# A change to a kernel

A Trainium2 kernel in raw Bass. Each change is traced through the code before it is run; then its result is given, and at the end why.

## The kernel

This version passes the check below.

~~~python
from contextlib import ExitStack
import concourse.bass as bass
from concourse import mybir
F32 = mybir.dt.float32
F32R = mybir.dt.float32r
BF16 = mybir.dt.bfloat16
I32 = mybir.dt.int32
U32 = mybir.dt.uint32
ALU = mybir.AluOpType
ACT = mybir.ActivationFunctionType
P = 128
LOG_P = 7
GROUP = 4
TILES = 2
FPB = 4
UNIT = 8
RING = 3
BUFS = 4
STAGE = 8 * P
TABLED = [6, 7, 8, 9, 20, 21, 22]
def feature_order(nemb):
    return [0] + [1 + f for f in range(nemb) if f not in TABLED] + [1 + f for f in TABLED]
def dlrm_tower(nc, dense, ids, tables, w1, w2, b2, w3, out):
    B = dense.shape[0]
    NEMB = len(tables)
    NF = NEMB + 1
    order = feature_order(NEMB)
    NT = len(TABLED)
    NG = NF - NT
    H1, H2 = w1.shape[2], w2.shape[1]
    PASSES = B // (P * TILES)
    NS = P * TILES
    TG = -(-NG // FPB)
    UNITS = P // (GROUP * UNIT)
    SHIFTS = (NF - 1) // 2
    ZC = 3
    ZR = NF * SHIFTS // ZC
    C1, O1, O2 = ZC + 1, H1 // P, H2 // P
    QS = NS // GROUP
    GT = P // GROUP
    TC = STAGE // P
    ROWS = [tables[f].shape[0] for f in TABLED]
    ids_t = ids.rearrange("(t p) f -> t p f", p=P)
    dense_t = dense.rearrange("(t p) d -> t p d", p=P)
    out_row = out.rearrange("b a -> a b")
    LAST = [("l1", 0), ("l1", 1), ("l2",), ("l3",)]
    LAG = 2
    TURN0, TURN1 = ([("turn", k, g) for g in range(TG)] for k in range(TILES))
    LOOKS = [("look", t) for t in range(NT)]
    FILLS = {
        "first": LOOKS + TURN0 + TURN1,
        "second": TURN0 + LOOKS + TURN1,
        "steady": TURN0 + LOOKS[:BUFS] + LAST[0:1] + LOOKS[BUFS:] + TURN1 + LAST[1:],
        "last": TURN0 + LOOKS + TURN1 + LAST,
    }
    assert len(FILLS["steady"]) % RING == 0
    def kind_of(i):
        return {0: "first", 1: "second", PASSES - 1: "last"}.get(i, "steady") if isinstance(i, int) else "steady"
    def fill_number(i, what):
        if isinstance(i, int) and i < LAG:
            return len(FILLS["first"]) * i + FILLS[kind_of(i)].index(what)
        before = len(FILLS["first"]) * LAG
        if isinstance(i, int) and i >= PASSES:
            return before + len(FILLS["steady"]) * (PASSES - LAG) + len(LAST) * (i - PASSES) + LAST.index(what)
        return (i - LAG) * len(FILLS["steady"]) + before + FILLS[kind_of(i)].index(what)
    def bank(i, what):
        if isinstance(i, int):
            return fill_number(i, what) % RING
        return (len(FILLS["first"]) * LAG + FILLS["steady"].index(what)) % RING
    with ExitStack() as ctx:
        def sb(name, shape, dt=F32):
            return ctx.enter_context(nc.sbuf_tensor(name, shape, dt))
        def psum(name, shape):
            return ctx.enter_context(nc.psum_tensor(name, shape, F32))
        def sem(name):
            return ctx.enter_context(nc.semaphore(name))
        idx = sb("idx", [P, TILES, NEMB], I32)
        emb = sb("emb", [P, TILES, NG, P])
        xt = sb("xt", [P, TILES, P, NF])
        ident = sb("ident", [P, P])
        row_of_int = sb("row_of_int", [P, TC], I32)
        row_of = sb("row_of", [P, TC])
        pick = sb("pick", [2 * NT, NT], BF16)
        ids_turned = sb("ids_turned", [2 * NT, B], BF16)
        table = sb("table", [P, NT, 2, TC, P], F32R)
        onehot = sb("onehot", [P, BUFS, TC, NS], F32R)
        zb = sb("zb", [P, GROUP * NF, QS])
        zs = sb("zs", [P, C1, NS])
        zs_hi = sb("zs_hi", [P, C1, NS], F32R)
        zs_lo = sb("zs_lo", [P, C1, NS], F32R)
        w1_hi = sb("w1_hi", [P, C1, H1], F32R)
        w1_lo = sb("w1_lo", [P, C1, H1], F32R)
        w2_hi = sb("w2_hi", [P, O1, H2], F32R)
        w2_lo = sb("w2_lo", [P, O1, H2], F32R)
        w3s = sb("w3s", [P, O2])
        b2s = sb("b2s", [P, O2])
        h1_hi = sb("h1_hi", [P, O1, NS], F32R)
        h1_lo = sb("h1_lo", [P, O1, NS], F32R)
        h2 = sb("h2", [P, O2, NS])
        yrow = h2[0:1, 0, :]
        ring = [psum(f"ring{r}", [P, 512]) for r in range(RING)]
        idb = psum("idb", [P, 2, NS])
        zps = [psum(f"zps{e}", [P, UNIT, P]) for e in range(2)]
        bounce = nc.dram_tensor("bounce", (GROUP, NF + 1, NF + SHIFTS, QS), F32, kind="Internal").ap()
        flat_zb = zb[:, :, :].rearrange("p m s -> p (m s)")
        IN_ZB = GROUP * NF * QS // STAGE
        stage = [zs[:, :, :].rearrange("p c s -> p (c s)")]
        stage += [flat_zb[:, x * STAGE:(x + 1) * STAGE] for x in range(IN_ZB)]
        NB_T = B // P
        ids_all = flat_zb[:, IN_ZB * STAGE:IN_ZB * STAGE + NB_T * NEMB].bitcast(I32).rearrange(
            "p (t f) -> p t f", f=NEMB)
        halves_int = h2[:, 0, 0:NB_T * 2 * NT].bitcast(I32).rearrange("p (t h) -> p t h", h=2 * NT)
        halves = h2[:, 1, 0:NB_T * 2 * NT].rearrange("p (t h) -> p t h", h=2 * NT)
        WPC = STAGE // H1
        PIECES = [("table", t) for t in range(NT)] + [("w2", 0)] + [("w1", c) for c in range(0, C1, WPC)]
        STAGE_OF = [n % len(stage) for n in range(len(PIECES))]
        def piece_before(n):
            return max([x for x in range(n) if STAGE_OF[x] == STAGE_OF[n]], default=None)
        consts_zero = sem("consts_zero")
        consts_made = sem("consts_made")
        stage_zero = sem("stage_zero")
        stage_loaded = [sem(f"stage_loaded{h}") for h in range(len(stage))]
        piece_hi = sem("piece_hi")
        piece_lo = sem("piece_lo")
        small_loaded = sem("small_loaded")
        ids_loaded = sem("ids_loaded")
        halves_step = sem("halves_step")
        ids_turned_full = sem("ids_turned_full")
        ids_turned_taken = sem("ids_turned_taken")
        bias_step = sem("bias_step")
        idx_ready = [sem(f"idx_ready{k}") for k in range(TILES)]
        dense_ready = [sem(f"dense_ready{k}") for k in range(TILES)]
        tile_opened = sem("tile_opened")
        gathered = [[sem(f"gathered{k}_{g}") for g in range(TG)] for k in range(TILES)]
        ring_full = sem("ring_full")
        ring_taken = sem("ring_taken")
        idb_opened = sem("idb_opened")
        idb_full = sem("idb_full")
        onehot_made = sem("onehot_made")
        z_full = [sem(f"z_full{e}") for e in range(2)]
        z_taken = [sem(f"z_taken{e}") for e in range(2)]
        sp_passed = sem("sp_passed")
        bounce_written = sem("bounce_written")
        bounce_read = sem("bounce_read")
        pool_written = sem("pool_written")
        pool_read = sem("pool_read")
        dense_placed = sem("dense_placed")
        zs_hi_made = sem("zs_hi_made")
        zs_lo_made = sem("zs_lo_made")
        h1_hi_made = sem("h1_hi_made")
        h1_lo_made = sem("h1_lo_made")
        h1_opened = sem("h1_opened")
        yrow_free = sem("yrow_free")
        def i_is(i, n):
            return isinstance(i, int) and i == n
        READ = []
        for shift in range(1, SHIFTS + 1):
            at = (shift - 1) * NF
            cuts = sorted({0, NF} | {c * ZR - at for c in range(ZC) if 0 < c * ZR - at < NF})
            READ += [(shift, a, b, (at + a) % ZR, (at + a) // ZR) for a, b in zip(cuts, cuts[1:])]
        READS = len(READ)
        WRITE = [(j, 0, NF) for j in range(GROUP)] + [(j, NF, NF + SHIFTS) for j in range(GROUP)]
        WRITES = len(WRITE)
        POOL_WRITES, POOL_READS = 2, 4
        def written_before(i):
            return 16 * (WRITES * i - (POOL_WRITES if i_is(i, PASSES) else 0))
        def read_before(i):
            return 16 * (READS * i - (POOL_READS if i_is(i, PASSES) else 0))
        def write_bounce(eng, writes, done):
            for j, m0, m1 in writes:
                eng.dma_start(bounce[j, 0:NF, m0:m1, :], zb[j * NF:(j + 1) * NF, j * NF:j * NF + m1 - m0, :]
                              ).then_inc(done, 16)
        def read_bounce(eng, reads, done):
            flat = bounce.rearrange("j n m s -> j (n m s)")
            step = (NF + SHIFTS + 1) * QS
            for shift, n0, n1, row, chunk in reads:
                diagonal = flat[:, shift * QS:shift * QS + NF * step].rearrange("j (n x) -> n j x", x=step)
                eng.dma_start(zs[row:row + n1 - n0, chunk, :].rearrange("n (j s) -> n j s", s=QS),
                              diagonal[n0:n1, :, 0:QS]).then_inc(done, 16)
        def turned(g):
            return range(g * FPB, min(NG, (g + 1) * FPB))
        PAIR_FILLS = -(-NT // 2)
        ZU = TILES * UNITS // 2
        def last_before(t):
            return max(x for x in range(NT) if x % BUFS == t % BUFS)
        block = ctx.enter_context(nc.Block())
        @block.sync
        def _(sp):
            def load_tile(i, k):
                t = TILES * i + k
                sp.dma_start(idx[:, k, :], ids_t[bass.ds(t, 1), :, :].rearrange("a p f -> p (a f)")
                             ).then_inc(idx_ready[k], 16)
                sp.dma_start(emb[:, k, 0, :], dense_t[bass.ds(t, 1), :, :].rearrange("a p d -> p (a d)")
                             ).then_inc(dense_ready[k], 16)
            for k in range(TILES):
                load_tile(0, k)
            sp.dma_start(ids_all, ids.rearrange("(t p) f -> p t f", p=P)).then_inc(ids_loaded, 16)
            sp.wait_ge(stage_zero, len(stage))
            for n, (kind, x) in enumerate(PIECES):
                if piece_before(n) is not None:
                    sp.wait_ge(piece_lo, piece_before(n) + 1)
                loaded, to = stage_loaded[STAGE_OF[n]], stage[STAGE_OF[n]]
                if kind == "table":
                    full = ROWS[x] // P
                    view = to.rearrange("p (c d) -> p c d", d=P)
                    sp.dma_start(view[:, 0:full, :], tables[TABLED[x]][0:full * P, :].rearrange("(c p) d -> p c d", p=P)
                                 ).then_inc(loaded, 16)
                    if ROWS[x] > full * P:
                        sp.dma_start(view[0:ROWS[x] - full * P, full, :], tables[TABLED[x]][full * P:ROWS[x], :]
                                     ).then_inc(loaded, 16)
                elif kind == "w2":
                    sp.dma_start(to.rearrange("p (c o) -> p c o", o=H2), w2.rearrange("(c p) o -> p c o", p=P)
                                 ).then_inc(loaded, 16)
                else:
                    sp.dma_start(to.rearrange("p (c o) -> p c o", o=H1), w1[:, x:x + WPC, :]
                                 ).then_inc(loaded, 16)
            sp.dma_start(w3s[:], w3).then_inc(small_loaded, 16)
            sp.dma_start(b2s[:], b2).then_inc(small_loaded, 16)
            def bounce_out(i, writes):
                for e in range(2):
                    sp.wait_ge(z_taken[e], ZU * i + ZU)
                    sp.sem_inc(sp_passed, 1)
                if not (isinstance(i, int) and i == 0):
                    sp.wait_ge(bounce_read, 16 * READS * i)
                    sp.sem_inc(sp_passed, 1)
                write_bounce(sp, writes, bounce_written)
            def bounce_in(i, reads):
                sp.wait_ge(bounce_written, written_before(i + 1))
                sp.sem_inc(sp_passed, 1)
                if i_is(i, PASSES - 1):
                    sp.wait_ge(pool_written, 16 * POOL_WRITES)
                if isinstance(i, int) and i == 0:
                    sp.wait_ge(bias_step, 1)
                else:
                    sp.wait_ge(zs_lo_made, i)
                read_bounce(sp, reads, bounce_read)
            def next_tile(i, k):
                sp.wait_ge(ring_full, fill_number(i, ("turn", k, TG - 1)) + 1)
                sp.sem_inc(sp_passed, 1)
                load_tile(i + 1, k)
            def one_pass(i):
                bounce_out(i - 1, WRITE)
                next_tile(i, 0)
                bounce_in(i - 1, READ)
                next_tile(i, 1)
            next_tile(0, 0)
            next_tile(0, 1)
            one_pass(1)
            with sp.Fori(LAG, PASSES - 1) as i:
                one_pass(i)
            bounce_out(PASSES - 2, WRITE)
            bounce_in(PASSES - 2, READ)
            bounce_out(PASSES - 1, WRITE[:-POOL_WRITES])
            bounce_in(PASSES - 1, READ[:-POOL_READS])
            sp.wait_ge(bounce_read, read_before(PASSES))
            sp.wait_ge(pool_read, 16 * POOL_READS)
        def piece_dmas(kind, x):
            return 2 if kind == "table" and ROWS[x] % P else 1
        def piece_loaded(n):
            return 16 * sum(piece_dmas(*PIECES[x]) for x in range(n + 1) if STAGE_OF[x] == STAGE_OF[n])
        def piece_split(kind, x):
            if kind == "table":
                return [table[:, x, h, :, :].rearrange("p c d -> p (c d)") for h in range(2)]
            if kind == "w2":
                return [w[:, :, :].rearrange("p c o -> p (c o)") for w in (w2_hi, w2_lo)]
            return [w[:, x:x + WPC, :].rearrange("p c o -> p (c o)") for w in (w1_hi, w1_lo)]
        @block.gpsimd
        def _(pool):
            def gather_tile(i, k):
                pool.wait_ge(idx_ready[k], 16 * i + 16)
                pool.sem_inc(tile_opened, 1)
                for g in range(TG):
                    for x in turned(g):
                        if x == 0:
                            continue
                        f = order[x] - 1
                        pool.indirect_dma_start(
                            emb[:, k, x, :], None, tables[f],
                            bass.IndirectOffsetOnAxis(ap=idx[:, k, f:f + 1].bitcast(U32), axis=0),
                        ).then_inc(gathered[k][g], 16)
            nc.gpsimd.memset(ident[:], 0.0).then_inc(consts_zero, 1)
            nc.gpsimd.memset(pick[:], 0.0).then_inc(consts_zero, 1)
            nc.gpsimd.iota(row_of_int[:], pattern=[[P, TC]], base=0, channel_multiplier=1).then_inc(consts_made, 1)
            pool.wait_ge(consts_zero, 2)
            nc.gpsimd.affine_select(out=ident[:], in_=ident[:], compare_op=ALU.not_equal, fill=1.0, base=0,
                                    pattern=[[-1, P]], channel_multiplier=1).then_inc(consts_made, 1)
            nc.gpsimd.affine_select(out=pick[:], in_=pick[:], compare_op=ALU.not_equal, fill=float(P), base=0,
                                    pattern=[[-1, NT]], channel_multiplier=1).then_inc(consts_zero, 1)
            pool.wait_ge(consts_zero, 3)
            nc.gpsimd.affine_select(out=pick[:], in_=pick[:], compare_op=ALU.not_equal, fill=1.0, base=-NT,
                                    pattern=[[-1, NT]], channel_multiplier=1).then_inc(consts_made, 1)
            for k in range(TILES):
                gather_tile(0, k)
            with pool.Fori(1, PASSES) as i:
                for k in range(TILES):
                    gather_tile(i, k)
            for e in range(2):
                pool.wait_ge(z_taken[e], ZU * PASSES)
            pool.wait_ge(bounce_read, 16 * READS * (PASSES - 1))
            write_bounce(pool, WRITE[-POOL_WRITES:], pool_written)
            pool.wait_ge(bounce_written, written_before(PASSES))
            pool.wait_ge(pool_written, 16 * POOL_WRITES)
            pool.wait_ge(zs_lo_made, PASSES - 1)
            read_bounce(pool, READ[-POOL_READS:], pool_read)
        def take_z(eng, copy, e, i, k, u):
            if k == 0 and u == e and not (isinstance(i, int) and i == 0):
                eng.wait_ge(bounce_written, 16 * WRITES * i)
            eng.wait_ge(z_full[e], ZU * i + (k * UNITS + u) // 2 + 1)
            s0 = k * GT + u * UNIT
            last = copy(zb[0:GROUP * NF, :, s0:s0 + UNIT],
                        zps[e][0:GROUP * NF, :, 0:GROUP * NF].rearrange("p g m -> p m g"))
            last.then_inc(z_taken[e], 1)
        @block.vector
        def _(dve):
            def make_onehot(i, t):
                dve.wait_ge(idb_full, PAIR_FILLS * i + t // 2 + 1)
                if t >= BUFS:
                    dve.wait_ge(ring_full, fill_number(i, ("look", t - BUFS)) + 1)
                elif not (isinstance(i, int) and i == 0):
                    dve.wait_ge(ring_full, fill_number(i - 1, ("look", last_before(t))) + 1)
                nc.vector.tensor_tensor(
                    onehot[:, t % BUFS, :, :],
                    idb[:, t % 2, :].unsqueeze(1).to_broadcast([P, TC, NS]),
                    row_of[:].unsqueeze(2).to_broadcast([P, TC, NS]),
                    ALU.is_equal).then_inc(onehot_made, 1)
            def split_h1(i, x):
                n = 2 * (i - LAG) + x + 1
                dve.wait_ge(h1_hi_made, n)
                nc.vector.scalar_tensor_tensor(
                    out=h1_lo[:, 2 * x:2 * x + 2, :].rearrange("p o s -> p (o s)"), in0=ring[bank(i, ("l1", x))][:],
                    scalar=0.0, in1=h1_hi[:, 2 * x:2 * x + 2, :].rearrange("p o s -> p (o s)").bitcast(F32),
                    op0=ALU.max, op1=ALU.subtract).then_inc(h1_lo_made, 1)
            def place_dense(i):
                dve.wait_ge(ring_taken, fill_number(i, ("turn", 1, TG - 1)) + 1)
                if not i_is(i, 0):
                    dve.wait_ge(zs_lo_made, i)
                for k in range(TILES):
                    nc.vector.tensor_copy(zs[:, ZC, :].rearrange("p (j k g) -> p k j g", j=GROUP, k=TILES)[:, k],
                                          xt[:, k, :, 0].rearrange("p (g j) -> p j g", j=GROUP)
                                          ).then_inc(dense_placed, 1)
            def split_zs(i):
                dve.wait_ge(zs_hi_made, i)
                nc.vector.tensor_tensor(zs_lo[:], zs[:], zs_hi[:].bitcast(F32), ALU.subtract).then_inc(zs_lo_made, 1)
            def piece_to_lo(n):
                hi, lo = piece_split(*PIECES[n])
                dve.wait_ge(piece_hi, n + 1)
                nc.vector.tensor_tensor(lo, stage[STAGE_OF[n]], hi.bitcast(F32), ALU.subtract).then_inc(piece_lo, 1)
            def one_pass(i, mlp, last):
                for t in range(BUFS, NT):
                    make_onehot(i, t)
                    if i_is(i, 0) and NT + t - BUFS < len(PIECES):
                        piece_to_lo(NT + t - BUFS)
                if i_is(i, 0):
                    dve.wait_ge(piece_lo, len(PIECES))
                    nc.vector.memset(zs[:], 1.0).then_inc(bias_step, 1)
                    dve.wait_ge(bias_step, 1)
                if not last:
                    if mlp:
                        split_h1(i, 0)
                    make_onehot(i + 1, 0)
                    make_onehot(i + 1, 1)
                take_z(dve, nc.vector.tensor_copy, 0, i, 0, 0)
                if not last:
                    make_onehot(i + 1, 2)
                    if mlp:
                        split_h1(i, 1)
                take_z(dve, nc.vector.tensor_copy, 0, i, 0, 2)
                if not last:
                    make_onehot(i + 1, 3)
                    if not i_is(i, 0):
                        split_zs(i)
                    place_dense(i)
                take_z(dve, nc.vector.tensor_copy, 0, i, 1, 0)
                take_z(dve, nc.vector.tensor_copy, 0, i, 1, 2)
                if last:
                    split_h1(i, 0)
                    split_h1(i, 1)
                    split_zs(i)
                    place_dense(i)
            for piece in stage:
                nc.vector.memset(piece[:, min(ROWS) // P * P:], 0.0).then_inc(stage_zero, 1)
            dve.wait_ge(ids_loaded, 16)
            for n, f in enumerate(TABLED):
                nc.vector.tensor_scalar(halves_int[:, :, n], ids_all[:, :, f], LOG_P, None,
                                        ALU.logical_shift_right).then_inc(halves_step, 1)
                nc.vector.tensor_scalar(halves_int[:, :, NT + n], ids_all[:, :, f], P - 1, None,
                                        ALU.bitwise_and).then_inc(halves_step, 1)
            dve.wait_ge(halves_step, 2 * NT)
            nc.vector.tensor_copy(halves, halves_int).then_inc(halves_step, 1)
            dve.wait_ge(consts_made, 3)
            nc.vector.tensor_copy(row_of[:], row_of_int[:]).then_inc(halves_step, 1)
            dve.wait_ge(halves_step, 2 * NT + 2)
            for n in range(NT):
                piece_to_lo(n)
                if n == 0 or n % 2 == 1:
                    make_onehot(0, (n + 1) // 2)
            one_pass(0, mlp=False, last=False)
            one_pass(1, mlp=False, last=False)
            with dve.Fori(LAG, PASSES - 1) as i:
                one_pass(i, mlp=True, last=False)
            one_pass(PASSES - 1, mlp=True, last=True)
            for x in range(2):
                split_h1(PASSES, x)
            split_zs(PASSES)
            for x in range(2):
                split_h1(PASSES + 1, x)
        @block.scalar
        def _(act):
            def take_turn(i, k, g):
                what = ("turn", k, g)
                fs = turned(g)
                act.wait_ge(ring_full, fill_number(i, what) + 1)
                if g == 0 and not i_is(i, 0):
                    act.wait_ge(dense_placed, TILES * i)
                nc.scalar.copy(xt[:, k, :, fs[0]:fs[-1] + 1],
                               ring[bank(i, what)][:, 0:len(fs) * P].rearrange("p (f s) -> p s f", f=len(fs))
                               ).then_inc(ring_taken, 1)
            def take_turns(i, k):
                for g in range(TG):
                    take_turn(i, k, g)
            def take_look(i, t):
                what = ("look", t)
                act.wait_ge(ring_full, fill_number(i, what) + 1)
                nc.scalar.copy(xt[:, :, :, NG + t], ring[bank(i, what)][:, 0:NS].rearrange("p (k s) -> p k s", k=TILES)
                               ).then_inc(ring_taken, 1)
            def take_l1(i, x):
                what = ("l1", x)
                act.wait_ge(ring_full, fill_number(i, what) + 1)
                nc.scalar.activation(h1_hi[:, 2 * x:2 * x + 2, :].rearrange("p o s -> p (o s)"),
                                     ring[bank(i, what)][:], ACT.Relu).then_inc(h1_hi_made, 1)
                act.wait_ge(h1_lo_made, 2 * (i - LAG) + x + 1)
                act.sem_inc(ring_taken, 1)
            def take_l2(i):
                what = ("l2",)
                act.wait_ge(ring_full, fill_number(i, what) + 1)
                act.wait_ge(yrow_free, 16 * (i - LAG) + 16)
                for o in range(O2):
                    last = nc.scalar.activation(h2[:, o, :], ring[bank(i, what)][:, o * NS:(o + 1) * NS], ACT.Relu,
                                                bias=b2s[:, o:o + 1])
                last.then_inc(ring_taken, 1)
            def take_l3(i):
                what = ("l3",)
                act.wait_ge(ring_full, fill_number(i, what) + 1)
                n = i - LAG
                nc.scalar.copy(yrow.rearrange("o (k g j) -> o j k g", k=TILES, j=GROUP),
                               ring[bank(i, what)][0:1, 0:NS].rearrange("o (j k g) -> o j k g", k=TILES, j=GROUP)
                               ).then_inc(ring_taken, 1)
                act.wait_ge(ring_taken, fill_number(i, what) + 1)
                act.dma_start(out_row[:, bass.ds(NS * n, NS)], yrow).then_inc(yrow_free, 16)
            def split_zs(i):
                act.wait_ge(bounce_read, read_before(i))
                if i_is(i, PASSES):
                    act.wait_ge(pool_read, 16 * POOL_READS)
                act.wait_ge(dense_placed, TILES * i)
                nc.scalar.copy(zs_hi[:], zs[:]).then_inc(zs_hi_made, 1)
            def piece_to_hi(n):
                act.wait_ge(stage_loaded[STAGE_OF[n]], piece_loaded(n))
                nc.scalar.copy(piece_split(*PIECES[n])[0], stage[STAGE_OF[n]]).then_inc(piece_hi, 1)
            def take_mlp(i, what):
                if what[0] == "l1":
                    take_l1(i, what[1])
                elif what[0] == "l2":
                    take_l2(i)
                else:
                    take_l3(i)
            def one_pass(i, mlp, last=False):
                if not i_is(i, 0):
                    take_turns(i, 0)
                for t in range(NT):
                    take_look(i, t)
                    if mlp and not last and t == BUFS - 1:
                        take_l1(i, 0)
                    if i_is(i, 0) and NT + t < len(PIECES):
                        piece_to_hi(NT + t)
                if i_is(i, 0):
                    take_turns(i, 0)
                if not last:
                    take_turns(i, 1)
                if i_is(i, 0):
                    act.wait_ge(bias_step, 1)
                take_z(act, nc.scalar.copy, 1, i, 0, 1)
                if mlp and not last:
                    take_l1(i, 1)
                take_z(act, nc.scalar.copy, 1, i, 0, 3)
                if last:
                    take_turns(i, 1)
                elif not i_is(i, 0):
                    split_zs(i)
                if mlp and not last:
                    take_l2(i)
                take_z(act, nc.scalar.copy, 1, i, 1, 1)
                if mlp and not last:
                    take_l3(i)
                take_z(act, nc.scalar.copy, 1, i, 1, 3)
                if last:
                    take_l1(i, 0)
                    take_l1(i, 1)
                    split_zs(i)
                    take_l2(i)
                    take_l3(i)
            for e in range(2):
                w = UNIT * P
                act.wait_ge(ids_turned_full, e + 1)
                nc.scalar.copy(ids_turned[:, e * w:(e + 1) * w], zps[e][0:2 * NT, :, :].rearrange("p t s -> p (t s)")
                               ).then_inc(ids_turned_taken, 1)
                if e == 0:
                    piece_to_hi(0)
                    piece_to_hi(1)
            for n in range(2, NT):
                piece_to_hi(n)
            act.sem_inc(yrow_free, 16)
            one_pass(0, mlp=False)
            one_pass(1, mlp=False)
            act.wait_ge(small_loaded, 32)
            with act.Fori(LAG, PASSES - 1) as i:
                one_pass(i, mlp=True)
            one_pass(PASSES - 1, mlp=True, last=True)
            for what in LAST:
                take_mlp(PASSES, what)
            split_zs(PASSES)
            for what in LAST:
                take_mlp(PASSES + 1, what)
            act.wait_ge(yrow_free, 16 * PASSES + 16)
        @block.tensor
        def _(pe):
            def open_bank(i, what):
                n = fill_number(i, what)
                if not isinstance(n, int) or n >= RING:
                    pe.wait_ge(ring_taken, n - RING + 1)
                return ring[bank(i, what)]
            def turn(i, k, g):
                ps = open_bank(i, ("turn", k, g))
                n = len([x for x in turned(g) if x > 0])
                pe.wait_ge(gathered[k][g], 16 * n * i + 16 * n)
                if g == 0:
                    pe.wait_ge(dense_ready[k], 16 * i + 16)
                for x, f in enumerate(turned(g)):
                    last = nc.tensor.transpose(ps[:, x * P:(x + 1) * P], emb[:, k, f, :], ident[:])
                last.then_inc(ring_full, 1)
            def broadcast_ids(i, pair):
                done = NT * i + 2 * pair
                if not isinstance(done, int) or done > 0:
                    pe.wait_ge(onehot_made, done)
                    pe.sem_inc(idb_opened, 1)
                for t in range(2 * pair, min(NT, 2 * pair + 2)):
                    last = nc.tensor.matmul(idb[:, t % 2, :], pick[:, t:t + 1].to_broadcast([2 * NT, P]), ids_turned[:, bass.ds(i * NS, NS)],
                                            start=True, stop=True)
                last.then_inc(idb_full, 1)
            def look_up(i, t):
                ps = open_bank(i, ("look", t))
                pe.wait_ge(onehot_made, NT * i + t + 1)
                for c in range(TC):
                    kk = min(P, ROWS[t] - c * P)
                    for h in range(2):
                        last = nc.tensor.matmul(ps[:, 0:NS], table[0:kk, t, h, c, :], onehot[0:kk, t % BUFS, c, :],
                                                start=(c == 0 and h == 0), stop=(c == TC - 1 and h == 1))
                last.then_inc(ring_full, 1)
            def products(i, k, u):
                e, nth = u % 2, (k * UNITS + u) // 2
                if not (isinstance(i, int) and i == 0 and nth == 0):
                    pe.wait_ge(z_taken[e], ZU * i + nth)
                for g in range(UNIT):
                    s = (u * UNIT + g) * GROUP
                    last = nc.tensor.matmul(
                        zps[e][0:GROUP * NF, g, 0:GROUP * NF], xt[:, k, s:s + GROUP, :].rearrange("p s f -> p (s f)"),
                        xt[:, k, s:s + GROUP, :].rearrange("p s f -> p (s f)"), start=True, stop=True)
                last.then_inc(z_full[e], 1)
            def split_product(ps, w_hi, w_lo, x_hi, x_lo, first, last_one):
                nc.tensor.matmul(ps, w_hi, x_hi, start=first, stop=False)
                nc.tensor.matmul(ps, w_hi, x_lo, start=False, stop=False)
                return nc.tensor.matmul(ps, w_lo, x_hi, start=False, stop=last_one)
            def layer1(i, x):
                ps = open_bank(i, ("l1", x))
                pe.wait_ge(zs_lo_made, i - LAG + 1)
                for o in range(2 * x, 2 * x + 2):
                    for c in range(C1):
                        kk = ZR + 1 if c == 0 else ZR if c < ZC else P
                        cols = slice(o * P, (o + 1) * P)
                        last = split_product(ps[:, (o % 2) * NS:(o % 2 + 1) * NS], w1_hi[0:kk, c, cols],
                                             w1_lo[0:kk, c, cols], zs_hi[0:kk, c, :], zs_lo[0:kk, c, :],
                                             c == 0, c == C1 - 1)
                last.then_inc(ring_full, 1)
            def layer2(i):
                ps = open_bank(i, ("l2",))
                for o in range(O2):
                    for c in range(O1):
                        if o == 0 and c % 2 == 0:
                            pe.wait_ge(h1_lo_made, 2 * (i - LAG) + c // 2 + 1)
                            pe.sem_inc(h1_opened, 1)
                        cols = slice(o * P, (o + 1) * P)
                        last = split_product(ps[:, o * NS:(o + 1) * NS], w2_hi[:, c, cols], w2_lo[:, c, cols],
                                             h1_hi[:, c, :], h1_lo[:, c, :], c == 0, c == O1 - 1)
                last.then_inc(ring_full, 1)
            def layer3(i):
                ps = open_bank(i, ("l3",))
                pe.wait_ge(ring_taken, fill_number(i, ("l2",)) + 1)
                for c in range(O2):
                    last = nc.tensor.matmul(ps[0:1, 0:NS], w3s[:, c:c + 1], h2[:, c, :],
                                            start=(c == 0), stop=(c == O2 - 1))
                last.then_inc(ring_full, 1)
            def layer(i, what):
                if what[0] == "l1":
                    layer1(i, what[1])
                elif what[0] == "l2":
                    layer2(i)
                else:
                    layer3(i)
            def one_pass(i, mlp, last):
                if not i_is(i, 0):
                    for g in range(TG):
                        turn(i, 0, g)
                for t in range(NT):
                    look_up(i, t)
                    if i_is(i, 0) and t % 2 == 0 and t + 2 < NT:
                        broadcast_ids(i, t // 2 + 1)
                    if not i_is(i, 0) and t % 2 == 1 and BUFS - 1 <= t < NT - 3:
                        broadcast_ids(i, (t + 3) // 2)
                    if mlp and not last and t == BUFS - 1:
                        layer(i, ("l1", 0))
                if not last:
                    broadcast_ids(i + 1, 0)
                if i_is(i, 0):
                    for g in range(TG):
                        turn(i, 0, g)
                if not last:
                    for g in range(TG):
                        turn(i, 1, g)
                pe.wait_ge(ring_taken, fill_number(i, (("turn", 0, TG - 1) if i_is(i, 0) else ("look", NT - 1))) + 1)
                products(i, 0, 0)
                products(i, 0, 1)
                if not last:
                    broadcast_ids(i + 1, 1)
                if mlp and not last:
                    layer(i, ("l1", 1))
                products(i, 0, 2)
                products(i, 0, 3)
                if mlp and not last:
                    layer(i, ("l2",))
                if last:
                    for g in range(TG):
                        turn(i, 1, g)
                pe.wait_ge(ring_taken, fill_number(i, ("turn", 1, TG - 1)) + 1)
                products(i, 1, 0)
                products(i, 1, 1)
                if not last:
                    broadcast_ids(i + 1, 2)
                    if mlp:
                        layer(i, ("l3",))
                products(i, 1, 2)
                products(i, 1, 3)
                if last:
                    for what in LAST:
                        layer(i, what)
            pe.wait_ge(consts_made, 3)
            pe.wait_ge(halves_step, 2 * NT + 2)
            for e in range(2):
                for t in range(UNIT):
                    last = nc.tensor.transpose(zps[e][0:2 * NT, t, :], halves[:, e * UNIT + t, :], ident[:])
                last.then_inc(ids_turned_full, 1)
                if e == 0:
                    pe.wait_ge(ids_turned_taken, 1)
                    broadcast_ids(0, 0)
            pe.wait_ge(ids_turned_taken, 2)
            one_pass(0, mlp=False, last=False)
            one_pass(1, mlp=False, last=False)
            with pe.Fori(LAG, PASSES - 1) as i:
                one_pass(i, mlp=True, last=False)
            one_pass(PASSES - 1, mlp=True, last=True)
            for i in (PASSES, PASSES + 1):
                for what in LAST:
                    layer(i, what)
def kernel(**inputs):
    import numpy as np
    import concourse.bacc as bacc
    from concourse.bass_utils import run_bass_kernel_spmd
    nc = bacc.Bacc("TRN2", target_bir_lowering=False, num_devices=1, dynamic_dma_scratch_size=8192)
    arrays = {}
    def dram(name, a):
        arrays[name] = np.ascontiguousarray(a)
        return nc.dram_tensor(name, arrays[name].shape, mybir.dt.from_np(arrays[name].dtype),
                              kind="ExternalInput").ap()
    ids = inputs["ids"]
    n = ids.shape[1] + 1
    order = feature_order(n - 1)
    w1 = np.asarray(inputs["W_top1"])
    pairs = n * (n - 1) // 2
    chunks = 3
    per = pairs // chunks
    w1_chunks = np.zeros((P, chunks + 1, w1.shape[1]), w1.dtype)
    for row in range(pairs):
        shift, a = row // n + 1, row % n
        b = (a + shift) % n
        lo, hi = min(order[a], order[b]), max(order[a], order[b])
        w1_chunks[row % per, row // per] = w1[lo * n - lo * (lo + 1) // 2 + hi - lo - 1]
    w1_chunks[per, 0] = np.asarray(inputs["b_top1"])
    w1_chunks[:, chunks] = w1[pairs:]
    args = dict(
        dense=dram("dense", inputs["r_dense"]), ids=dram("ids", ids),
        tables=[dram(f"tbl_{f}", inputs[f"tbl_{f}"]) for f in range(n - 1)],
        w1=dram("w1", w1_chunks),
        w2=dram("w2", inputs["W_top2"]),
        b2=dram("b2", np.asarray(inputs["b_top2"]).reshape(-1, P).T),
        w3=dram("w3", np.asarray(inputs["W_top3"]).reshape(-1, P).T),
    )
    out = nc.dram_tensor("scores", (ids.shape[0], 1), F32, kind="ExternalOutput").ap()
    dlrm_tower(nc, out=out, **args)
    r = run_bass_kernel_spmd(nc, [arrays], core_ids=[0])
    return r.results[0]["scores"]
~~~

## The check

Each version is built for the chip and then run in the instruction-level simulator with its race detector on. The run must end, and the outputs must be finite and agree with the reference within bounds. A version can fail by a data race, a semaphore race, a deadlock, NaN or inf, wrong values, a read of memory that it has not written, or a refusal by the build. The simulator fills memory that was never written with NaN and refuses most reads of bytes that still belong to an earlier tile. The race detector takes semaphore waits and drains, with what follows from them, as order. Queue order serves between TensorE's matmuls and transposes, except in the row-tile case below; on another engine it does not order a compute instruction's write after an earlier compute instruction's read, whatever the distance. It also counts as data races, when nothing orders them, two engines on one PSUM bank and 32-partition quadrant, reads included; two matmuls from different row tiles of one tiling mode into one bank and quadrant; and two Pool instructions in which different Q7 cores both read or both write the same 16 partitions, the cores being counted from each operand's start partition. A wait on an engine's compute instruction covers its earlier compute instructions. Most reads of SBUF or PSUM bytes last written under another tensor's name are refused, padding included.

## Change 1, to the kernel above

~~~diff
--- before.py
+++ after.py
@@ -47,12 +47,16 @@
     LAG = 2
     TURN0, TURN1 = ([("turn", k, g) for g in range(TG)] for k in range(TILES))
     LOOKS = [("look", t) for t in range(NT)]
+    OPEN = TURN0[:RING] + LOOKS[:1] + TURN0[RING:]
     FILLS = {
         "first": LOOKS + TURN0 + TURN1,
-        "second": TURN0 + LOOKS + TURN1,
-        "steady": TURN0 + LOOKS[:BUFS] + LAST[0:1] + LOOKS[BUFS:] + TURN1 + LAST[1:],
-        "last": TURN0 + LOOKS + TURN1 + LAST,
+        "second": OPEN + LOOKS[1:] + TURN1,
+        "steady": OPEN + LOOKS[1:BUFS] + LAST[0:1] + LOOKS[BUFS:] + TURN1 + LAST[1:],
+        "last": OPEN + LOOKS[1:] + TURN1,
     }
+    TAIL = [(PASSES + n, what) for n, what in (
+        (-1, LAST[0]), (-1, LAST[1]), (-1, LAST[2]), (0, LAST[0]), (-1, LAST[3]), (0, LAST[1]), (0, LAST[2]),
+        (1, LAST[0]), (0, LAST[3]), (1, LAST[1]), (1, LAST[2]), (1, LAST[3]))]
     assert len(FILLS["steady"]) % RING == 0
     def kind_of(i):
         return {0: "first", 1: "second", PASSES - 1: "last"}.get(i, "steady") if isinstance(i, int) else "steady"
@@ -60,8 +64,8 @@
         if isinstance(i, int) and i < LAG:
             return len(FILLS["first"]) * i + FILLS[kind_of(i)].index(what)
         before = len(FILLS["first"]) * LAG
-        if isinstance(i, int) and i >= PASSES:
-            return before + len(FILLS["steady"]) * (PASSES - LAG) + len(LAST) * (i - PASSES) + LAST.index(what)
+        if isinstance(i, int) and (i, what) in TAIL:
+            return before + len(FILLS["steady"]) * (PASSES - 1 - LAG) + len(FILLS["last"]) + TAIL.index((i, what))
         return (i - LAG) * len(FILLS["steady"]) + before + FILLS[kind_of(i)].index(what)
     def bank(i, what):
         if isinstance(i, int):
@@ -162,6 +166,9 @@
         WRITE = [(j, 0, NF) for j in range(GROUP)] + [(j, NF, NF + SHIFTS) for j in range(GROUP)]
         WRITES = len(WRITE)
         POOL_WRITES, POOL_READS = 2, 4
+        late_zs = emb[:, 0, :, :].rearrange("p f d -> p (f d)")[:, 0:C1 * NS].rearrange("p (c s) -> p c s", s=NS)
+        def zs_of(i):
+            return late_zs if i_is(i, PASSES - 1) else zs
         def written_before(i):
             return 16 * (WRITES * i - (POOL_WRITES if i_is(i, PASSES) else 0))
         def read_before(i):
@@ -170,12 +177,12 @@
             for j, m0, m1 in writes:
                 eng.dma_start(bounce[j, 0:NF, m0:m1, :], zb[j * NF:(j + 1) * NF, j * NF:j * NF + m1 - m0, :]
                               ).then_inc(done, 16)
-        def read_bounce(eng, reads, done):
+        def read_bounce(eng, i, reads, done):
             flat = bounce.rearrange("j n m s -> j (n m s)")
             step = (NF + SHIFTS + 1) * QS
             for shift, n0, n1, row, chunk in reads:
                 diagonal = flat[:, shift * QS:shift * QS + NF * step].rearrange("j (n x) -> n j x", x=step)
-                eng.dma_start(zs[row:row + n1 - n0, chunk, :].rearrange("n (j s) -> n j s", s=QS),
+                eng.dma_start(zs_of(i)[row:row + n1 - n0, chunk, :].rearrange("n (j s) -> n j s", s=QS),
                               diagonal[n0:n1, :, 0:QS]).then_inc(done, 16)
         def turned(g):
             return range(g * FPB, min(NG, (g + 1) * FPB))
@@ -231,9 +238,11 @@
                     sp.wait_ge(pool_written, 16 * POOL_WRITES)
                 if isinstance(i, int) and i == 0:
                     sp.wait_ge(bias_step, 1)
+                elif i_is(i, PASSES - 1):
+                    sp.wait_ge(bias_step, 2)
                 else:
                     sp.wait_ge(zs_lo_made, i)
-                read_bounce(sp, reads, bounce_read)
+                read_bounce(sp, i, reads, bounce_read)
             def next_tile(i, k):
                 sp.wait_ge(ring_full, fill_number(i, ("turn", k, TG - 1)) + 1)
                 sp.sem_inc(sp_passed, 1)
@@ -300,8 +309,8 @@
             write_bounce(pool, WRITE[-POOL_WRITES:], pool_written)
             pool.wait_ge(bounce_written, written_before(PASSES))
             pool.wait_ge(pool_written, 16 * POOL_WRITES)
-            pool.wait_ge(zs_lo_made, PASSES - 1)
-            read_bounce(pool, READ[-POOL_READS:], pool_read)
+            pool.wait_ge(bias_step, 2)
+            read_bounce(pool, PASSES - 1, READ[-POOL_READS:], pool_read)
         def take_z(eng, copy, e, i, k, u):
             if k == 0 and u == e and not (isinstance(i, int) and i == 0):
                 eng.wait_ge(bounce_written, 16 * WRITES * i)
@@ -332,15 +341,15 @@
                     op0=ALU.max, op1=ALU.subtract).then_inc(h1_lo_made, 1)
             def place_dense(i):
                 dve.wait_ge(ring_taken, fill_number(i, ("turn", 1, TG - 1)) + 1)
-                if not i_is(i, 0):
+                if not i_is(i, 0) and not i_is(i, PASSES - 1):
                     dve.wait_ge(zs_lo_made, i)
                 for k in range(TILES):
-                    nc.vector.tensor_copy(zs[:, ZC, :].rearrange("p (j k g) -> p k j g", j=GROUP, k=TILES)[:, k],
+                    nc.vector.tensor_copy(zs_of(i)[:, ZC, :].rearrange("p (j k g) -> p k j g", j=GROUP, k=TILES)[:, k],
                                           xt[:, k, :, 0].rearrange("p (g j) -> p j g", j=GROUP)
                                           ).then_inc(dense_placed, 1)
             def split_zs(i):
                 dve.wait_ge(zs_hi_made, i)
-                nc.vector.tensor_tensor(zs_lo[:], zs[:], zs_hi[:].bitcast(F32), ALU.subtract).then_inc(zs_lo_made, 1)
+                nc.vector.tensor_tensor(zs_lo[:], zs_of(i - 1)[:, :, :], zs_hi[:].bitcast(F32), ALU.subtract).then_inc(zs_lo_made, 1)
             def piece_to_lo(n):
                 hi, lo = piece_split(*PIECES[n])
                 dve.wait_ge(piece_hi, n + 1)
@@ -373,9 +382,9 @@
                 take_z(dve, nc.vector.tensor_copy, 0, i, 1, 0)
                 take_z(dve, nc.vector.tensor_copy, 0, i, 1, 2)
                 if last:
-                    split_h1(i, 0)
-                    split_h1(i, 1)
-                    split_zs(i)
+                    dve.wait_ge(ring_full, fill_number(i, ("turn", 0, TG - 1)) + 1)
+                    nc.vector.memset(late_zs, 1.0).then_inc(bias_step, 1)
+                    dve.wait_ge(bias_step, 2)
                     place_dense(i)
             for piece in stage:
                 nc.vector.memset(piece[:, min(ROWS) // P * P:], 0.0).then_inc(stage_zero, 1)
@@ -399,11 +408,11 @@
             with dve.Fori(LAG, PASSES - 1) as i:
                 one_pass(i, mlp=True, last=False)
             one_pass(PASSES - 1, mlp=True, last=True)
-            for x in range(2):
-                split_h1(PASSES, x)
-            split_zs(PASSES)
-            for x in range(2):
-                split_h1(PASSES + 1, x)
+            for i, what in TAIL:
+                if what[0] == "l1":
+                    split_h1(i, what[1])
+                if what == LAST[1] and i <= PASSES:
+                    split_zs(i)
         @block.scalar
         def _(act):
             def take_turn(i, k, g):
@@ -415,8 +424,8 @@
                 nc.scalar.copy(xt[:, k, :, fs[0]:fs[-1] + 1],
                                ring[bank(i, what)][:, 0:len(fs) * P].rearrange("p (f s) -> p s f", f=len(fs))
                                ).then_inc(ring_taken, 1)
-            def take_turns(i, k):
-                for g in range(TG):
+            def take_turns(i, k, gs=range(TG)):
+                for g in gs:
                     take_turn(i, k, g)
             def take_look(i, t):
                 what = ("look", t)
@@ -452,7 +461,7 @@
                 if i_is(i, PASSES):
                     act.wait_ge(pool_read, 16 * POOL_READS)
                 act.wait_ge(dense_placed, TILES * i)
-                nc.scalar.copy(zs_hi[:], zs[:]).then_inc(zs_hi_made, 1)
+                nc.scalar.copy(zs_hi[:], zs_of(i - 1)[:, :, :]).then_inc(zs_hi_made, 1)
             def piece_to_hi(n):
                 act.wait_ge(stage_loaded[STAGE_OF[n]], piece_loaded(n))
                 nc.scalar.copy(piece_split(*PIECES[n])[0], stage[STAGE_OF[n]]).then_inc(piece_hi, 1)
@@ -465,9 +474,11 @@
                     take_l3(i)
             def one_pass(i, mlp, last=False):
                 if not i_is(i, 0):
-                    take_turns(i, 0)
+                    take_turns(i, 0, range(RING))
                 for t in range(NT):
                     take_look(i, t)
+                    if not i_is(i, 0) and t == 0:
+                        take_turns(i, 0, range(RING, TG))
                     if mlp and not last and t == BUFS - 1:
                         take_l1(i, 0)
                     if i_is(i, 0) and NT + t < len(PIECES):
@@ -475,10 +486,12 @@
                 if i_is(i, 0):
                     take_turns(i, 0)
                 if not last:
-                    take_turns(i, 1)
+                    take_turns(i, 1, range(RING))
                 if i_is(i, 0):
                     act.wait_ge(bias_step, 1)
                 take_z(act, nc.scalar.copy, 1, i, 0, 1)
+                if not last:
+                    take_turns(i, 1, range(RING, TG))
                 if mlp and not last:
                     take_l1(i, 1)
                 take_z(act, nc.scalar.copy, 1, i, 0, 3)
@@ -492,12 +505,6 @@
                 if mlp and not last:
                     take_l3(i)
                 take_z(act, nc.scalar.copy, 1, i, 1, 3)
-                if last:
-                    take_l1(i, 0)
-                    take_l1(i, 1)
-                    split_zs(i)
-                    take_l2(i)
-                    take_l3(i)
             for e in range(2):
                 w = UNIT * P
                 act.wait_ge(ids_turned_full, e + 1)
@@ -515,11 +522,10 @@
             with act.Fori(LAG, PASSES - 1) as i:
                 one_pass(i, mlp=True)
             one_pass(PASSES - 1, mlp=True, last=True)
-            for what in LAST:
-                take_mlp(PASSES, what)
-            split_zs(PASSES)
-            for what in LAST:
-                take_mlp(PASSES + 1, what)
+            for i, what in TAIL:
+                take_mlp(i, what)
+                if what == LAST[1] and i <= PASSES:
+                    split_zs(i)
             act.wait_ge(yrow_free, 16 * PASSES + 16)
         @block.tensor
         def _(pe):
@@ -607,10 +613,13 @@
                     layer3(i)
             def one_pass(i, mlp, last):
                 if not i_is(i, 0):
-                    for g in range(TG):
+                    for g in range(RING):
                         turn(i, 0, g)
                 for t in range(NT):
                     look_up(i, t)
+                    if not i_is(i, 0) and t == 0:
+                        for g in range(RING, TG):
+                            turn(i, 0, g)
                     if i_is(i, 0) and t % 2 == 0 and t + 2 < NT:
                         broadcast_ids(i, t // 2 + 1)
                     if not i_is(i, 0) and t % 2 == 1 and BUFS - 1 <= t < NT - 3:
@@ -623,11 +632,14 @@
                     for g in range(TG):
                         turn(i, 0, g)
                 if not last:
-                    for g in range(TG):
+                    for g in range(RING):
                         turn(i, 1, g)
                 pe.wait_ge(ring_taken, fill_number(i, (("turn", 0, TG - 1) if i_is(i, 0) else ("look", NT - 1))) + 1)
                 products(i, 0, 0)
                 products(i, 0, 1)
+                if not last:
+                    for g in range(RING, TG):
+                        turn(i, 1, g)
                 if not last:
                     broadcast_ids(i + 1, 1)
                 if mlp and not last:
@@ -648,9 +660,6 @@
                         layer(i, ("l3",))
                 products(i, 1, 2)
                 products(i, 1, 3)
-                if last:
-                    for what in LAST:
-                        layer(i, what)
             pe.wait_ge(consts_made, 3)
             pe.wait_ge(halves_step, 2 * NT + 2)
             for e in range(2):
@@ -666,9 +675,8 @@
             with pe.Fori(LAG, PASSES - 1) as i:
                 one_pass(i, mlp=True, last=False)
             one_pass(PASSES - 1, mlp=True, last=True)
-            for i in (PASSES, PASSES + 1):
-                for what in LAST:
-                    layer(i, what)
+            for i, what in TAIL:
+                layer(i, what)
 def kernel(**inputs):
     import numpy as np
     import concourse.bacc as bacc
~~~

### Trace

1. The diff, in order.
 - OPEN puts look 0 after the first RING turns of k=0. "last" loses LAST, and TAIL lists 12 closing fills.
 - `fill_number` numbers TAIL entries from the end of pass PASSES-1.
 - `late_zs` is a view of `emb[:, 0]`; `zs_of(PASSES-1)` returns it.
 - `read_bounce` takes i. SP and Pool wait `bias_step` 2 in place of `zs_lo_made` for the last pass.
 - `place_dense` and both `split_zs` go through `zs_of`. DVE gains a memset of `late_zs`.
 - DVE, ACT and PE run TAIL in place of their old endings.
 - ACT and PE split turns k=0 around look 0, and turns k=1 around products(0,0..1) and `take_z`.

2. Sizes. The printed lines fit NF=27, NT=7, NG=20, TG=5, C1=4, NS=256. `ids_turned` is filled from 2·UNIT=16 tiles of 128, so B=2048 and PASSES=8. Fill counts: first 17, second 6+6+5=17, steady 6+3+1+3+5+3=21 (divisible by 3), last 17.

3. Do the numbers run on without gap? Pass 2 starts at 34 and pass 7 at 34+105=139. TAIL base is 34+21·5+17=156, which is 139+17. TAIL ends at 167, so 168 fills in all; the old code had 34+126+8=168. For a loop variable `isinstance(i, int)` skips the TAIL branch, and the bank comes from (34+index)%3, the same in every trip. The numbering holds.

4. Do PE and ACT follow that order?
 - Steady PE: turns 0–2, look 0, turns 3–4, looks 1–3, l1-0, looks 4–6, turns k=1 0–2, products 0 and 1, turns k=1 3–4, l1-1, l2, l3.
 - Steady ACT takes the same sequence, with `take_z(1,i,0,1)` between k=1 turns 2 and 3.
 - Pass 0 keeps looks, then turns 0, then turns 1. Pass 7 keeps k=1 turns whole, after products(0,3) on PE and after `take_z(...,0,3)` on ACT.
 The orders agree with FILLS in all four kinds.

5. Can the k=1 split deadlock? PE turn(1,3) needs turn(1,0) taken, which ACT does before its `take_z`. That `take_z` needs products(0,1), which PE issues before turn(1,3). In pass 0 ACT waits `bias_step` 1 in between; DVE reaches that memset after `piece_lo`, fed by ACT's earlier `piece_to_hi` calls, and needs nothing from turns 3–4. Then DVE's `make_onehot(1,2)` needs broadcast_ids(1,1), after turns 3–4 on PE, whose takes follow `bias_step`. No cycle.

6. Does a late turn overwrite `xt` in use? k=1 turns write `xt[:,1]`; products(i,0,*) read `xt[:,0]`. Earlier readers products(i-1,1,*) precede on PE the matmul whose `ring_full` ACT waits for. products(i,1,*) wait `ring_taken` of turn(1,4). Feature 0 is guarded by `dense_placed` at g==0. Closed.

7. Who owns `emb[:,0]` when DVE memsets it? SP's last load is next_tile(6,·), filling pass 7; Pool's last gather is i=7. PE turn(7,0,g) waits those DMAs and reads them. DVE waits `ring_full` 139+5+1=145, the fill of turn(7,0,4), covering all five groups and hence the DMAs before them. The view is 1024 of 2560 floats per partition, still tensor `emb`, F32, so no foreign name and no overrun.

8. Who writes `late_zs` before its reads? The memset sets all four chunks to 1.0 and raises `bias_step` to 2. DVE waits 2 before `place_dense(7)` writes chunk 3; SP and Pool wait 2 before their DMAs write rows 0–116 of chunks 0–2. Row 117 of chunk 0 stays 1.0 for the bias. ACT's `split_zs(8)` waits `bounce_read`, `pool_read` 64 and `dense_placed` 16; DVE reads after `zs_hi_made` 8. All bytes are written and ordered.

9. What did the removed `zs_lo_made` 7 wait protect? It kept pass 7's data out of `zs` while pass 6's was read. The target is now another buffer. `zs` keeps pass 6 data: bounce_in(6) and `place_dense(6)` still wait `zs_lo_made` 6, and nothing writes `zs` afterwards.

10. Can ACT's wait in `split_zs(7)` for `bounce_read` 16·READS·7 now be met by reads of pass 7? Those may be in flight at the time. The Trainium skill's DMA page warns that two DMAs sharing a semaphore can fill each other's count. Here SP, in `bounce_out(7)`, waits `bounce_read` 16·READS·7 before `bounce_in(7)` issues anything, so the threshold is already reached by passes 0–6 alone. The final wait counts every DMA. Closed by that SP line.

11. TAIL, run by hand. l1(7) needs `zs_lo_made` 6, given by passes 1–6. After (7,l1-1), ACT and DVE run split_zs(7), making 7 for l1(8,0); after (8,l1-1), split_zs(8) makes 8 for l1(9,0). No later work feeds either split.
 - `zs_hi` overwrite: ACT has waited `ring_full` of the second l1, so PE has read it.
 - `h1_hi` of (8,0): written after `ring_full` of fill 159, behind layer2(7) on PE. `h1_lo` follows `h1_hi_made`.
 - h2: take_l2(8) waits `yrow_free` 112; the initial 16 plus take_l3(2..7) is 16+96=112, with l3(7) earlier. layer3(7) precedes layer2(8) on PE.
 - The last wait, 16·8+16=144, matches eight l3 takes.

12. PSUM: may PE refill a bank while ACT or DVE reads it? `open_bank` waits n-2 takes, and take_l1 raises `ring_taken` only after `h1_lo_made`, so DVE has finished. In TAIL, fill 159 waits 157, which is l1(7,0)'s take. The PSUM page's collision rule, keep engines apart by bank, is met.

13. Weighing. No fault was found in order, count or contents. The riskiest new access is the bounce DMA into `late_zs` on reused `emb` bytes, closed by `dve.wait_ge(ring_full, fill_number(i, ("turn", 0, TG - 1)) + 1)` and the waits on `bias_step` 2. Some doubt remains over the shared `bounce_read` count in the detector's view. The forecast is a pass.

Verdict before the run: it passes the check (chance of passing: 87 in 100).

### Result

The version passed the check.

## Why change 1 passed

A near version deadlocked:

~~~text
DeadlockException: Deadlock detected!
simulate(): machine quiescent with 47 timeline(s) still parked — deadlock:
  core 0 I-1142: parked on SemWait { wait: SyncWait { sync_type: semaphore, id: 133, ant_name: Some("ring_full"), wait_mode: sem_ge_imm, wait_value: Some(160), wait_reg: None }, receive_overhead_ns: 8 }
  core 0 I-2591: parked on SemWait { wait: SyncWait { sync_type: semaphore, id: 149, ant_name: Some("zs_lo_made"), wait_mode: sem_ge_imm, wait_value: Some(7), wait_reg: None }, receive_overhead_ns: 29 }
~~~

From that version to this one:

~~~diff
--- before.py
+++ after.py
@@ -413,5 +413,5 @@
                     split_h1(i, what[1])
                 if what == LAST[1] and i <= PASSES:
-                    split_zs(i + 1)
+                    split_zs(i)
         @block.scalar
         def _(act):
@@ -526,5 +526,5 @@
                 take_mlp(i, what)
                 if what == LAST[1] and i <= PASSES:
-                    split_zs(i + 1)
+                    split_zs(i)
             act.wait_ge(yrow_free, 16 * PASSES + 16)
         @block.tensor
~~~

The easiest place to break was the new TAIL loop. It is walked separately by ACT, DVE and PE, and must keep the numbered splits in step with `pe.wait_ge(zs_lo_made, i - LAG + 1)` in `layer1`. In TAIL, `i` names the pass at which a layer fill runs. `split_zs(i)` splits the sample of pass `i - 1`, through `zs_of(i - 1)`, and DVE waits `zs_hi_made` to reach `i`.

Splits 1 to 6 run inside the passes, so both counts stand at 6 on entering TAIL. After (7, LAST[1]) the call is `split_zs(7)`, and after (8, LAST[1]) it is `split_zs(8)`. Each raises the counts by one, to the value that the next `layer1` awaits.

The near version called `split_zs(i + 1)` on both engines. ACT's first call, `split_zs(8)`, could raise `zs_hi_made` only to 7, while DVE waited for 8. `zs_lo_made` then stayed at 6.

The message fits. One instruction is parked on `zs_lo_made` 7, the value for `layer1(8, 0)`. Another waits for `ring_full` 160, which is fill 159 plus one, the take of (8, LAST[0]). That DVE was the engine holding the chain is likely, since the printed lines do not name `zs_hi_made`. The deciding rule comes from the code: a wait needs enough increments before it.

On a chip. No chip run of this version is shown, and a pass in the simulator leaves that open.

The trace in hindsight. The forecast was right. Step 11 decided it: it runs TAIL by hand and finds "split_zs(7), making 7 for l1(8,0)", the very count on which the near version stopped. Recounted: 34+21·5+17=156, the take of fill 159 awaits `ring_full` 160, `turn(7,0,4)` gives 145, and `yrow_free` reaches 112 and 144. Step 2 inferred its sizes, as the inputs' shapes are not printed; the message's 160 and 7 agree with 8 passes and 156 fills before TAIL. Step 5 followed the DVE chain only in pass 0 and did not trace SP's bounce chain in a steady pass. The pass settles, in the simulator, step 13's doubt over the shared `bounce_read` count; step 10's wait in `bounce_out(7)` orders it.

To carry over. When a closing sequence is reordered into a shared list, recount by hand, for each list entry, the semaphore value that every engine's call awaits against the increments made before it; here an index one too high on two engines leaves the count one short.
